# A change to a kernel

A Trainium2 kernel in raw Bass. Each change is traced through the code before it is run; then its result is given, and at the end why.

## The inputs

The reference program's inputs, by name, type and shape:

~~~text
x: float32 [32, 128, 256]
ctx_1024: float32 [32, 128, 256]
L0_attn_Wq: float32 [256, 256]
L0_attn_Wk: float32 [256, 256]
L0_attn_Wv: float32 [256, 256]
L0_attn_Wo: float32 [256, 256]
L0_xattn_Wi_w: float32 [8, 768]
L0_xattn_Wi_b: float32 [8]
L0_xattn_Wf_w: float32 [8, 768]
L0_xattn_Wf_b: float32 [8]
L0_xattn_gn_w: float32 [256]
L0_xattn_gn_b: float32 [256]
L0_ffn_router_w: float32 [256, 16]
L0_ffn_router_b: float32 [16]
L0_ffn_w1: float32 [16, 256, 512]
L0_ffn_b1: float32 [16, 512]
L0_ffn_w2: float32 [16, 512, 256]
L0_ffn_b2: float32 [16, 256]
~~~

## The kernel

This version passes the check below. Parts that the changes do not touch are left out, as marked.

~~~python
import concourse.bass as bass
import concourse.mybir as mybir
import numpy as np
from contextlib import ExitStack
F32 = mybir.dt.float32
F32R = mybir.dt.float32r
BF16 = mybir.dt.bfloat16
U32 = mybir.dt.uint32
I32 = mybir.dt.int32
ALU = mybir.AluOpType
ACT = mybir.ActivationFunctionType
AX = mybir.AxisListType
P = 128
SEQS, LEN, DIM = 32, 128, 256
CH = DIM // P
A_HEADS, X_HEADS = 16, 8
A_DH, X_DH = DIM // A_HEADS, DIM // X_HEADS
TOKENS = SEQS * LEN
EXPERTS, TOP_K, HID = 16, 4, 512
HC = HID // P
EPS = 1e-5
TAU = X_DH ** 0.5
MASKED = -1e30
ROWS = 256
BLOCKS = ROWS // P
REGION = TOKENS + ROWS
C_ROW = DIM + EXPERTS
PAY = C_ROW + 16
MAX_TILES = TOKENS * TOP_K // ROWS + EXPERTS
OUT_ROWS = TOKENS + ROWS
CROSS_LAGS = 8
NORMS = 2 + X_HEADS
GROUPS = X_DH + 1
C_ID, C_TRI, C_CAUSAL, C_BLOCK, C_TRIX, C_CENTRE, C_IOTA, C_BASE, C_THR, C_SEL, C_END = (
    0, 128, 256, 384, 512, 640, 768, 784, 800, 800 + 256, 800 + 256 + 16)
HL_ROWS = 104
def shape_constants():
# ... lines 38 to 47 left out
    c[:, C_THR:C_THR + 256] = np.tile(ROWS * np.r_[np.arange(1, 16), 10 ** 9], EXPERTS)
# ... lines 49 to 51 left out
    rows = np.arange(SEQS + BLOCKS, dtype=np.int32)[None, :] * P + np.arange(P, dtype=np.int32)[:, None]
    return c, rows
class Step:
    def __init__(self, sem, n=1):
        self.sem, self.n = sem, n
    def at(self, t, j=None):
        return self.n * t + (self.n if j is None else j)
def has(t):
    return not (isinstance(t, int) and t < 0)
def skewed(engine, items, lags, body):
    def peeled(i):
        body(i, i % 2, lambda lag: 0 <= i - lag < items, lambda lag: (i - lag) // 2)
    first, last = lags + 2 - lags % 2, items - items % 2
    for i in range(first):
        peeled(i)
    with engine.Fori(first // 2, last // 2) as k:
        for u in range(2):
            body(2 * k + u, u, lambda lag: True, lambda lag: k + (u - lag) // 2)
    for i in range(last, items + lags):
        peeled(i)
def decoder_layer(nc, x, ctx_t, w_qk_t, w_v_t, w_o_t, gate_w_t, gate_b, gn_w, gn_b,
                  router_w, router_b, w1, b1, w2, b2, consts, row_ids, out):
    stack = ExitStack()
    with stack:
        def sb(name, shape, dt=F32):
            return stack.enter_context(nc.sbuf_tensor(name, shape, dt))
        def step(name, n=1):
            return Step(stack.enter_context(nc.semaphore(name)), n)
        psum = stack.enter_context(nc.psum_tensor("psum", [P, 8, 512], F32))
        banks = [psum[:, i, :] for i in range(8)]
        routed = nc.dram_tensor("routed_rows", [EXPERTS * REGION, PAY], F32, kind="Internal").ap()
# ... lines 83 to 95 left out
        half = sb("half", [P, X_HEADS])
        eps = sb("eps", [P, X_HEADS])
        gate_bias = sb("gate_bias", [40, 1])
        minus_bias = sb("minus_bias", [X_HEADS, 1])
        gnw = sb("gnw", [P, DIM])
        gnb = sb("gnb", [P, DIM])
        rbias = sb("rbias", [P, EXPERTS])
        rw = sb("rw", [P, CH, EXPERTS])
        b2_sb = sb("b2_sb", [EXPERTS, DIM])
        b1_sb = sb("b1_sb", [P, EXPERTS, HC])
        gw = sb("gw", [P, 3 * CH, 2 * X_HEADS])
        gw_t = sb("gw_t", [P, 2 * CH, 40])
        wqk = sb("wqk", [P, CH, 2 * DIM])
        wv = sb("wv", [P, CH, DIM])
        wo = sb("wo", [P, CH, DIM])
        a_stat = sb("a_stat", [P, 2, 6])
        a_mv = sb("a_mv", [P, 2, 2])
        a_var = sb("a_var", [P, 2])
        a_rstd = sb("a_rstd", [P, 2])
        a_xn = sb("a_xn", [P, 2, DIM])
        a_xnt = sb("a_xnt", [P, CH, 2, P])
        a_qk = sb("a_qk", [P, 2, 2 * DIM])
        a_vt = sb("a_vt", [P, 2, CH, 2, P])
        a_z = sb("a_z", [P, 4, P])
        a_p = sb("a_p", [P, 4, P])
        a_pn = sb("a_pn", [P, 4, P])
        a_max = sb("a_max", [P, 4])
        a_neg = sb("a_neg", [P, 4])
        a_sum = sb("a_sum", [P, 4])
        a_inv = sb("a_inv", [P, 4])
        a_z2 = sb("a_z2", [P, CH, 2, P])
        ps_t, ps_qk, ps_av, ps_z, ps_z2, ps_o = banks[0], banks[1:3], banks[3], banks[4], banks[5], banks[6]
        ld_cst = step("ld_cst", 16)
        ld_sel = step("ld_sel", 16)
        ld_x = [step(f"ld_x{u}", 16) for u in range(2)]
        ld_wa = step("ld_wa", 48)
        ld_small = step("ld_small", 16 * 9)
        ld_b1 = step("ld_b1", 16)
        cst_ready = step("cst_ready", 2)
        a_stats = step("a_stats", 4)
        a_norm = step("a_norm", 2)
        a_ready = step("a_ready", 2)
        a_t = step("a_t")
        a_tc = step("a_tc")
        a_proj = step("a_proj", 2)
        a_projc = step("a_projc", 2)
        a_v = step("a_v")
        a_vc = step("a_vc")
        a_zz = step("a_zz")
        a_zm = step("a_zm", 3)
        a_e = step("a_e", 4)
        a_sc = step("a_sc", 2)
        a_pv = step("a_pv")
        a_pvc = step("a_pvc")
        a_o = step("a_o")
        a_res = step("a_res")
        PAIRS = SEQS // 2
# ... lines 153 to 264 left out
        w_tc = step("w_tc")
        init_mm = step("init_mm")
        init_add = step("init_add")
        args = step("args", 2)
        decay = step("decay", 2)
        weigh = step("weigh", 2)
        scatter = [step(f"scatter{u}", 16 * TOP_K) for u in range(2)]
        store = [step(f"store{u}", 16) for u in range(2)]
        trash_dma = step("trash_dma", 16)
        tiling = step("tiling")
        tail = step("tail", 16)
        w_in = sb("w_in", [P, 2, CH * HID + HC * DIM])
        W1N = CH * HID
        WN = CH * HID + HC * DIM
        parts = [sb(f"w_parts{k}", [P, WN], F32R)[:] for k in range(4)]
        xt_rows = sb("xt_rows", [P, BLOCKS, PAY])
        e_wt = sb("e_wt", [P, 2, BLOCKS, EXPERTS])
        e_id = sb("e_id", [P, 2, BLOCKS], U32)
        e_xh = sb("e_xh", [P, CH, ROWS], F32R)
        e_xl = sb("e_xl", [P, CH, ROWS], F32R)
        e_b1 = sb("e_b1", [P, HC])
        e_h = sb("e_h", [P, HC, ROWS])
        e_hh = sb("e_hh", [P, HC, ROWS], F32R)
        e_hl = sb("e_hl", [P, HC, ROWS], F32R)
        e_y = [sb(f"e_y{k}", [P, DIM]) for k in range(BLOCKS)]
        e_idx = sb("e_idx", [P, BLOCKS], U32)
        with nc.sbuf_tensor("res", [P, SEQS, DIM], F32) as res:
# ... lines 292 to 313 left out
        out_v = out[0:TOKENS, :].rearrange("(b t) d -> t b d", t=P)
        block = stack.enter_context(nc.Block())
        def tile_bounds(engine, four):
            return [0 if isinstance(four, int) and four + k == 0 else
                    engine.value_load(t_first[0:1, bass.ds(4 * four + k, 1)], min_val=k and 1, max_val=MAX_TILES)
                    for k in range(5)]
        def load_w(engine, e, u):
            engine.dma_start(w_in[:, u, 0:W1N].rearrange("p (c n) -> p c n", c=CH),
                             w1[bass.ds(e, 1)].rearrange("a (c p) n -> p (a c) n", p=P)).then_inc(ld_w[u].sem, 16)
            engine.dma_start(w_in[:, u, W1N:].rearrange("p (c n) -> p c n", c=HC),
                             w2[bass.ds(e, 1)].rearrange("a (c p) n -> p (a c) n", p=P)).then_inc(ld_w[u].sem, 16)
        def parity(i):
            return i % 2
        def seq(t):
            return res[:, bass.ds(t, 1), :].rearrange("p a d -> p (a d)")
        @block.sync
        def _(sp):
            sp.dma_start(cst[:], consts).then_inc(ld_cst.sem, 16)
            def load_x(p, u):
                sp.dma_start(res[:, bass.ds(2 * p, 2), :], x_v[:, bass.ds(2 * p, 2), :]).then_inc(ld_x[u].sem, 16)
            load_x(0, 0)
            load_x(1, 1)
            sp.dma_start(wqk[:], w_qk_t.rearrange("(c p) n -> p c n", p=P)).then_inc(ld_wa.sem, 16)
            sp.dma_start(wv[:], w_v_t.rearrange("(c p) n -> p c n", p=P)).then_inc(ld_wa.sem, 16)
            sp.dma_start(wo[:], w_o_t.rearrange("(c p) n -> p c n", p=P)).then_inc(ld_wa.sem, 16)
            with sp.Fori(1, PAIRS // 2) as k:
                for u in range(2):
# ... lines 341 to 344 left out
            for dst, src in ((gnb, gn_b), (gnw, gn_w), (rbias, router_b)):
                sp.dma_start(dst[:], src.rearrange("(a n) -> a n", a=1).to_broadcast([P, dst.shape[1]])
                             ).then_inc(ld_small.sem, 16)
            for row, at in ((0, X_HEADS), (32, 0)):
# ... lines 349 to 379 left out
            def write_tail(e):
                row = sp.value_load(t_end[0:1, bass.ds(e, 1)], min_val=0, max_val=(EXPERTS - 1) * REGION + TOKENS)
                if has(e - 1):
                    sp.wait_ge(tail.sem, tail.at(e - 1))
                sp.dma_start(routed[bass.ds(row, ROWS), :].rearrange("(k p) n -> p k n", p=P), pad[:]
                             ).then_inc(tail.sem, 16)
            def load_rows(i, e, row):
                sp.wait_ge(tail.sem, tail.at(e))
                if has(i - 1):
                    sp.wait_ge(rows_t.sem, rows_t.at(i - 1))
                if has(i - 1):
                    sp.wait_ge(rows_meta.sem, rows_meta.at(i - 1))
                sp.dma_start(xt_rows[:], routed[bass.ds(row, ROWS), :].rearrange("(k p) n -> p k n", p=P)
                             ).then_inc(ld_rows.sem, 16)
            def expert(e, first, end, tail_follows):
                if tail_follows:
                    write_tail(e + 1)
                def load(i):
                    load_rows(i, e, nc.s_assert_within(
                        (i - first) * ROWS + e * REGION, 0, EXPERTS * REGION - ROWS,
                        skip_runtime_bounds_check_because="an expert's tiles lie in its region"))
                load(first)
                with sp.If(end > first + 1):
                    with sp.Fori(first + 1, end) as i:
                        load(i)
            def four_experts(four, last):
                at = tile_bounds(sp, four)
                for u in range(4):
                    expert(4 * four + u, at[u], at[u + 1], tail_follows=not (last and u == 3))
# ... lines 409 to 419 left out
        def _(pool):
# ... lines 421 to 423 left out
            def attention(i, u, on, half_):
                if on(0):
                    pool.wait_ge(a_stats.sem, a_stats.at(i))
                    if has(i - 1):
                        pool.wait_ge(a_ready.sem, a_ready.at(i - 1))
                    pool.tensor_tensor(a_var[:], a_mv[:, :, 1], eps[:, 0:2], ALU.add).then_inc(a_norm.sem, 1)
                    pool.wait_ge(a_norm.sem, a_norm.at(i, 1))
                    pool.tensor_tensor(a_rstd[:], a_var[:], half[:, 0:2], ALU.pow).then_inc(a_norm.sem, 1)
            skewed(pool, PAIRS, 4, attention)
            pool.wait_ge(setup.sem, setup.at(0))
# ... lines 434 to 472 left out
            def add(i):
                pool.wait_ge(y_out.sem, y_out.at(i))
                pool.wait_ge(rows_meta.sem, rows_meta.at(i))
                pool.tensor_copy(e_idx[:], e_id[:, bass.ds(parity(i), 1)].rearrange("p a k -> p (a k)")
                                 ).then_inc(idx_out.sem, 1)
                pool.drain()
                for k in range(BLOCKS):
                    pool.indirect_dma_start(out, bass.IndirectOffsetOnAxis(ap=e_idx[:, k:k + 1], axis=0),
                                            e_y[k][:], None, compute_op=ALU.add).then_inc(added.sem, 16)
                pool.wait_ge(added.sem, added.at(i))
# ... lines 483 to 486 left out
        def _(dve):
# ... lines 488 to 496 left out
            dve.memset(n_half[:], -0.5)
            dve.memset(n_var[:], 1.0)
            dve.memset(n_mv[:], 1.0)
            dve.memset(gw_t[:], 0.0)
            dve.wait_ge(ld_cst.sem, ld_cst.at(0))
            dve.tensor_copy(ident_r[:], ident)
            dve.tensor_copy(causal_r[:], cst[:, C_CAUSAL:C_CAUSAL + P].rearrange("p (a j) -> p a j", a=1)
                            .to_broadcast([P, 4, P]))
            dve.tensor_copy(tri_before[:], cst[:, C_TRIX:C_TRIX + P])
            dve.tensor_copy(sel_r[:].rearrange("k (h j) -> k h j", j=P), cst[0:HL_ROWS, C_SEL:C_SEL + 2 * X_HEADS]
                            .rearrange("k (h a) -> k h a", a=1).to_broadcast([HL_ROWS, 2 * X_HEADS, P]))
            def attention(i, u, on, half_):
                if on(2):
                    dve.wait_ge(a_t.sem, a_t.at(i - 2))
                    if has(i - 3):
                        dve.wait_ge(a_v.sem, a_v.at(i - 3))
                    dve.tensor_copy(a_xnt[:].rearrange("p c b i -> p (c b i)"), ps_t[:, :]).then_inc(a_tc.sem, 1)
                if on(3):
                    dve.wait_ge(a_zz.sem, a_zz.at(i - 3))
                    if has(i - 4):
                        dve.wait_ge(a_e.sem, a_e.at(i - 4))
                    dve.scalar_tensor_tensor(a_z[:], ps_z[:, :].rearrange("p (k j) -> p k j", k=4), A_DH ** -0.5,
                                             block_mask.rearrange("p (a j) -> p a j", a=1).to_broadcast([P, 4, P]),
                                             ALU.mult, ALU.add).then_inc(a_zm.sem, 1)
                    dve.wait_ge(a_zm.sem, a_zm.at(i - 3, 1))
                    dve.tensor_reduce(a_max[:], a_z[:], AX.X, ALU.max).then_inc(a_zm.sem, 1)
                    dve.wait_ge(a_zm.sem, a_zm.at(i - 3, 2))
                    dve.tensor_scalar(a_neg[:], a_max[:], -1.0, None, ALU.mult).then_inc(a_zm.sem, 1)
                if on(4):
                    dve.wait_ge(a_o.sem, a_o.at(i - 4))
                    pair = res[:, bass.ds(2 * (i - 4), 2), :]
                    dve.tensor_tensor(pair, pair, ps_o[:, :].rearrange("p (b d) -> p b d", b=2),
                                      ALU.add).then_inc(a_res.sem, 1)
                if on(1):
                    dve.wait_ge(a_norm.sem, a_norm.at(i - 1))
                    if has(i - 2):
                        dve.wait_ge(a_t.sem, a_t.at(i - 2))
                    for b in range(2):
                        dve.tensor_scalar(a_xn[:, b], res[:, bass.ds(2 * (i - 1) + b, 1), :].rearrange(
                            "p a d -> p (a d)"), a_mv[:, b, 0:1], a_rstd[:, b:b + 1], ALU.subtract, ALU.mult
                            ).then_inc(a_ready.sem, 1)
                if on(0):
                    dve.wait_ge(ld_x[u].sem, ld_x[u].at(half_(0)))
                    if has(i - 1):
                        dve.wait_ge(a_norm.sem, a_norm.at(i - 1))
                    if has(i - 1):
                        dve.wait_ge(a_ready.sem, a_ready.at(i - 1))
                    for b in range(2):
                        dve.bn_stats(a_stat[:, b], res[:, 2 * i + b, :] if isinstance(i, int) else
                                     res[:, bass.ds(2 * i + b, 1), :].rearrange("p a d -> p (a d)")
                                     ).then_inc(a_stats.sem, 1)
                    dve.drain()
                    for b in range(2):
                        dve.bn_aggr(a_mv[:, b], a_stat[:, b]).then_inc(a_stats.sem, 1)
                if on(3):
                    dve.wait_ge(a_e.sem, a_e.at(i - 3))
                    if has(i - 4):
                        dve.wait_ge(a_pv.sem, a_pv.at(i - 4))
                    dve.reciprocal(a_inv[:], a_sum[:]).then_inc(a_sc.sem, 1)
                    dve.wait_ge(a_sc.sem, a_sc.at(i - 3, 1))
                    dve.tensor_tensor(a_pn[:], a_p[:], a_inv[:].rearrange("p (k a) -> p k a", a=1)
                                      .to_broadcast([P, 4, P]), ALU.mult).then_inc(a_sc.sem, 1)
            skewed(dve, PAIRS, 4, attention)
            def split_w(e, u, quarter):
                at = slice(quarter * WN // 4, (quarter + 1) * WN // 4)
                dve.wait_ge(w_hi_s.sem, w_hi_s.at(e, quarter + 1))
                dve.tensor_tensor(w_lo[u][:, at], w_in[:, u % 2, at], w_hi[u][:, at].bitcast(F32), ALU.subtract
                                  ).then_inc(w_lo_s.sem, 1)
            dve.wait_ge(ld_small.sem, ld_small.at(0))
            dve.tensor_scalar(minus_bias[:], gate_bias[0:X_HEADS], -1.0, None, ALU.mult)
            dve.drain()
            dve.drain()
            dve.tensor_copy(pad[:, :, C_ROW].bitcast(I32), rows_id[:, SEQS:SEQS + BLOCKS]).then_inc(setup.sem, 1)
            dve.drain().then_inc(setup.sem, 1)
            for column, at in ((0, X_HEADS), (32, 0)):
                heads_, out_ = slice(at, at + X_HEADS), slice(column, column + X_HEADS)
                dve.tensor_copy(gw_t[:, 0:CH, out_], gw[:, 0:CH, heads_])
                dve.tensor_tensor(gw_t[:, CH:, out_], gw[:, CH:2 * CH, heads_], gw[:, 2 * CH:3 * CH, heads_], ALU.add)
            dve.drain().then_inc(setup.sem, 1)
            dve.tensor_copy(r_base[:], cst[:, C_BASE:C_BASE + EXPERTS]).then_inc(setup.sem, 1)
            dve.drain()
            def cross(i, u, on, half_):
# ... lines 579 to 626 left out
                if on(5):
# ... lines 628 to 630 left out
                    dve.drain()
                    with nc.allow_low_precision(reason="zeros and ones"):
                        dve.tensor_reduce(r_maskb[:], r_hot[:].rearrange("p k e -> p e k"), AX.X, ALU.add
                                          ).then_inc(masks.sem, 1)
# ... lines 635 to 665 left out
                if on(1):
# ... lines 667 to 669 left out
                    if has(i - 3):
                        dve.wait_ge(maxt.sem, maxt.at(i - 3))
                    dve.tensor_tensor(x_m[32:40, v], x_am[32:40, :], x_ncs[32:40, :], ALU.subtract
                                      ).then_inc(row_max.sem, 1)
                if on(7):
                    dve.wait_ge(init_mm.sem, init_mm.at(i - 7))
                    if on(1):
                        dve.wait_ge(v_tc.sem, v_tc.at(i - 1))
                    if not (isinstance(i, int) and i < 9):
                        dve.wait_ge(store[v].sem, store[v].at(half_(7) - 1))
                    dve.tensor_tensor(o_init[:, v], ps_init, seq(i - 7), ALU.add).then_inc(init_add.sem, 1)
# ... lines 681 to 695 left out
                dve.drain()
                if isinstance(i, int) and i < 8:
                    split_w(i // 4, i // 4, i % 4)
            skewed(dve, SEQS, CROSS_LAGS, cross)
            dve.tensor_tensor(t_cnt[:], r_base[:], cst[:, C_BASE:C_BASE + EXPERTS], ALU.subtract)
            dve.tensor_copy(t_end[:], r_base[:])
            dve.drain()
# ... lines 703 to 712 left out
            def meta(i):
                dve.wait_ge(ld_rows.sem, ld_rows.at(i))
                if has(i - 2):
                    dve.wait_ge(idx_out.sem, idx_out.at(i - 2))
                    dve.wait_ge(y_out.sem, y_out.at(i - 2))
                dve.tensor_copy(e_wt[:, bass.ds(parity(i), 1)].rearrange("p a k e -> p (a k) e"),
                                xt_rows[:, :, DIM:C_ROW])
                dve.tensor_copy(e_id[:, bass.ds(parity(i), 1)].rearrange("p a k -> p (a k)"),
                                xt_rows[:, :, C_ROW].bitcast(U32)).then_inc(rows_meta.sem, 1)
            def rows(i):
                dve.wait_ge(rows_hi.sem, rows_hi.at(i))
                dve.tensor_tensor(e_xl[:], ps_x, e_xh[:].bitcast(F32), ALU.subtract).then_inc(rows_lo.sem, 1)
            def tile(i, e, split=None):
                for m in range(HC):
                    if split and m < HC - 1:
                        split_w(*split, m)
                    if m == HC - 1:
                        meta(i + 1)
                    dve.wait_ge(gelu[m].sem, gelu[m].at(i))
                    if has(i - 1):
                        dve.wait_ge(down.sem, down.at(i - 1))
                    dve.tensor_tensor(e_hl[:, m], e_h[:, m], e_hh[:, m].bitcast(F32), ALU.subtract
                                      ).then_inc(h_lo[m].sem, 1)
                rows(i + 1)
                if split:
                    split_w(*split, 3)
                dve.wait_ge(down.sem, down.at(i))
                if has(i - 1):
                    dve.wait_ge(added.sem, added.at(i - 1))
                for k in range(BLOCKS):
                    dve.tensor_scalar(e_y[k][:], ps_y[k], e_wt[:, bass.ds(parity(i), 1), k, bass.ds(e, 1)].rearrange(
                        "p a b -> p (a b)"), None, ALU.mult).then_inc(y_out.sem, 1)
            def expert(e, u, first, end, splits):
                tile(first, e, (e + 2, (u + 2) % 4) if splits else None)
                with dve.If(end > first + 1):
                    with dve.Fori(first + 1, end) as i:
                        tile(i, e)
            meta(0)
            rows(0)
            def four_experts(four, last):
                at = tile_bounds(dve, four)
                for u in range(4):
                    expert(4 * four + u, u, at[u], at[u + 1], splits=not last or u < 2)
            four_experts(0, False)
            with dve.Fori(1, EXPERTS // 4 - 1) as four:
                four_experts(four, False)
            four_experts(EXPERTS // 4 - 1, True)
        @block.scalar
        def _(act):
            act.preload_act_table_set("natural_log_exp_and_others")
            def attention(i, u, on, half_):
                if on(3):
                    act.wait_ge(a_zm.sem, a_zm.at(i - 3))
                    if has(i - 4):
                        act.wait_ge(a_sc.sem, a_sc.at(i - 4))
                    for k in range(4):
                        act.activation(a_p[:, k], a_z[:, k], ACT.Exp, bias=a_neg[:, k:k + 1],
                                       accum_out=a_sum[:, k:k + 1]).then_inc(a_e.sem, 1)
                if on(2):
                    if has(i - 3):
                        act.wait_ge(a_zz.sem, a_zz.at(i - 3))
                    for b in range(2):
                        act.wait_ge(a_proj.sem, a_proj.at(i - 2, b + 1))
                        act.copy(a_qk[:, b], ps_qk[b][:, :]).then_inc(a_projc.sem, 1)
                    act.wait_ge(a_v.sem, a_v.at(i - 2))
                    if has(i - 4):
                        act.wait_ge(a_pv.sem, a_pv.at(i - 4))
                    act.copy(a_vt[:, u].rearrange("p c b i -> p (c b i)"), ps_av).then_inc(a_vc.sem, 1)
                if on(3):
                    act.wait_ge(a_pv.sem, a_pv.at(i - 3))
                    if has(i - 4):
                        act.wait_ge(a_o.sem, a_o.at(i - 4))
                    act.copy(a_z2[:].rearrange("p c b i -> p (c b i)"), ps_z2[:, :]).then_inc(a_pvc.sem, 1)
            skewed(act, PAIRS, 4, attention)
            def split_w(e, u, half_of_e, quarters=range(4)):
                act.wait_ge(ld_w[u % 2].sem, ld_w[u % 2].at(half_of_e))
                for quarter in quarters:
                    at = slice(quarter * WN // 4, (quarter + 1) * WN // 4)
                    act.copy(w_hi[u][:, at], w_in[:, u % 2, at]).then_inc(w_hi_s.sem, 1)
            def refill(e, u):
                act.wait_ge(w_lo_s.sem, w_lo_s.at(e))
                load_w(act, e + 2, u % 2)
            act.wait_ge(setup.sem, setup.at(0))
            def cross(i, u, on, half_):
                v = (u + 1) % 2
# ... lines 798 to 805 left out
                if on(1):
# ... lines 807 to 809 left out
                    if has(i - 3):
                        act.wait_ge(scores.sem, scores.at(i - 3))
                        act.wait_ge(gates.sem, gates.at(i - 3))
                    act.copy(x_qt[:, v], ps_qt).then_inc(q_tc.sem, 1)
                if on(5):
                    act.wait_ge(rx_t.sem, rx_t.at(i - 5))
                    if has(i - 6):
                        act.wait_ge(logits.sem, logits.at(i - 6))
                    act.copy(r_xt[:], ps_xt).then_inc(rx_tc.sem, 1)
                if on(2):
                    for k in range(2):
# ... lines 821 to 843 left out
                if on(6):
                    act.wait_ge(w_t.sem, w_t.at(i - 6))
                    if has(i - 7):
                        act.wait_ge(init_mm.sem, init_mm.at(i - 7))
                    act.copy(r_ct[:], ps_ct).then_inc(w_tc.sem, 1)
                if on(1):
                    act.wait_ge(a_run.sem, a_run.at(i - 1))
                    if has(i - 3):
                        act.wait_ge(args.sem, args.at(i - 3))
                    act.copy(x_hl[0:40, v], x_am[:]).then_inc(a_high.sem, 1)
                if on(0):
                    act.wait_ge(mean_r.sem, mean_r.at(i))
# ... lines 856 to 859 left out
                if on(4):
                    act.wait_ge(mean_r.sem, mean_r.at(i))
                    if not (isinstance(i, int) and i < 6):
                        act.wait_ge(scatter[u].sem, scatter[u].at(half_(4) - 1))
                    act.activation(pay[:, u, 0:DIM], seq(i - 4), ACT.Identity, bias=n_mr[:, 1:2], scale=n_rstd[:, 1:2]
                                   ).then_inc(ln3_x.sem, 1)
                if isinstance(i, int) and i < 8:
                    split_w(i // 4, i // 4, 0, [i % 4])
                if isinstance(i, int) and i == 9:
                    refill(0, 0)
                    refill(1, 1)
            skewed(act, SEQS, CROSS_LAGS, cross)
            def rows(i):
                act.wait_ge(rows_t.sem, rows_t.at(i))
                if has(i - 1):
                    act.wait_ge(up[HC - 1].sem, up[HC - 1].at(i - 1))
                act.copy(e_xh[:], ps_x).then_inc(rows_hi.sem, 1)
            def tile(i):
                for m in range(HC):
                    act.wait_ge(up[m].sem, up[m].at(i))
                    if has(i - 1):
                        act.wait_ge(h_lo[m].sem, h_lo[m].at(i - 1))
                        act.wait_ge(down.sem, down.at(i - 1))
                    act.activation(e_h[:, m], ps_hid[m], ACT.Gelu, bias=e_b1[:, m:m + 1])
                    act.activation(e_hh[:, m], ps_hid[m], ACT.Gelu, bias=e_b1[:, m:m + 1]
                                   ).then_inc(gelu[m].sem, 1)
                rows(i + 1)
            def expert(e, u, half_, first, end, splits, loads):
                if splits:
                    split_w(e + 2, (u + 2) % 4, half_ + 1)
                act.drain()
                act.copy(e_b1[:], b1_sb[:, bass.ds(e, 1)].rearrange("p a m -> p (a m)"))
                act.drain()
                tile(first)
                if loads:
                    refill(e + 2, u)
                with act.If(end > first + 1):
                    with act.Fori(first + 1, end) as i:
                        tile(i)
            act.wait_ge(ld_b1.sem, ld_b1.at(0))
            act.wait_ge(init_add.sem, init_add.at(SEQS - 1))
            act.wait_ge(tiling.sem, tiling.at(0))
            rows(0)
            def four_experts(four, last):
                at = tile_bounds(act, four)
                for u in range(4):
                    expert(4 * four + u, u, 2 * four + u // 2, at[u], at[u + 1], splits=not last or u < 2,
                           loads=not last)
            four_experts(0, False)
            with act.Fori(1, EXPERTS // 4 - 1) as four:
                four_experts(four, False)
            four_experts(EXPERTS // 4 - 1, True)
        @block.tensor
        def _(pe):
            pe.wait_ge(ld_cst.sem, ld_cst.at(0))
            pe.wait_ge(ld_wa.sem, ld_wa.at(0))
            def attention(i, u, on, half_):
                if on(2):
                    pe.wait_ge(a_ready.sem, a_ready.at(i - 2))
                    if has(i - 3):
                        pe.wait_ge(a_tc.sem, a_tc.at(i - 3))
                    for c in range(CH):
                        for b in range(2):
                            mm = pe.transpose(ps_t[:, (2 * c + b) * P:(2 * c + b + 1) * P],
                                              a_xn[:, b, c * P:(c + 1) * P], ident)
                    mm.then_inc(a_t.sem, 1)
                if on(3):
                    pe.wait_ge(a_projc.sem, a_projc.at(i - 3))
                    if has(i - 4):
                        pe.wait_ge(a_zm.sem, a_zm.at(i - 4))
                    for b in range(2):
                        for c in range(CH):
                            mm = pe.matmul(ps_z[:, (2 * b + c) * P:(2 * b + c + 1) * P],
                                           a_qk[:, b, DIM + c * P:DIM + (c + 1) * P],
                                           a_qk[:, b, c * P:(c + 1) * P], start=True, stop=True)
                    mm.then_inc(a_zz.sem, 1)
                if on(4):
                    pe.wait_ge(a_pvc.sem, a_pvc.at(i - 4))
                    if has(i - 5):
                        pe.wait_ge(a_res.sem, a_res.at(i - 5))
                    for b in range(2):
                        for c in range(CH):
                            mm = pe.matmul(ps_o[:, b * DIM:(b + 1) * DIM], a_z2[:, c, b], wo[:, c],
                                           start=(c == 0), stop=(c == CH - 1))
                    mm.then_inc(a_o.sem, 1)
                if on(2):
                    pe.wait_ge(a_tc.sem, a_tc.at(i - 2))
                    for b in range(2):
                        if has(i - 3):
                            pe.wait_ge(a_projc.sem, a_projc.at(i - 3, b + 1))
                        for c in range(CH):
                            mm = pe.matmul(ps_qk[b][:, :], a_xnt[:, c, b], wqk[:, c], start=(c == 0), stop=(c == 1))
                        mm.then_inc(a_proj.sem, 1)
                    if has(i - 3):
                        pe.wait_ge(a_vc.sem, a_vc.at(i - 3))
                    for m in range(CH):
                        for c in range(CH):
                            mm = pe.matmul(ps_av[:, m * 2 * P:(m + 1) * 2 * P], wv[:, c, m * P:(m + 1) * P],
                                           a_xnt[:, c].rearrange("p b i -> p (b i)"), start=(c == 0), stop=(c == 1))
                    mm.then_inc(a_v.sem, 1)
                if on(3):
                    pe.wait_ge(a_sc.sem, a_sc.at(i - 3))
                    pe.wait_ge(a_vc.sem, a_vc.at(i - 3))
                    if has(i - 4):
                        pe.wait_ge(a_pvc.sem, a_pvc.at(i - 4))
                    for c in range(CH):
                        for b in range(2):
                            mm = pe.matmul(ps_z2[:, (2 * c + b) * P:(2 * c + b + 1) * P], a_pn[:, 2 * b + c],
                                           a_vt[:, (u + 1) % 2, c, b], start=True, stop=True)
                    mm.then_inc(a_pv.sem, 1)
            skewed(pe, PAIRS, 4, attention)
# ... lines 971 to 973 left out
            if has(PAIRS - 1):
                pe.wait_ge(a_pvc.sem, a_pvc.at(PAIRS - 1))
            def cross(i, u, on, half_):
                v = (u + 1) % 2
# ... lines 978 to 993 left out
                def decay_args(k):
                    pe.wait_ge(a_scan.sem, a_scan.at(i - 2))
                    if has(i - 3):
                        pe.wait_ge(decay.sem, decay.at(i - 3, k + 1))
                    pe.matmul(ps_arg[k], ident_r[:], causal_r[:].rearrange("p h i -> p (h i)"),
                              start=True, stop=False)
                    pe.matmul(ps_arg[k], x_hl[:, u], sel_a[:, k * 4 * P:(k + 1) * 4 * P], start=False, stop=False)
                    for h in range(4):
                        mm = pe.matmul(ps_arg[k][:, h * P:(h + 1) * P], sel_max[:, 4 * k + h], x_hl[:, u],
                                       start=False, stop=(h == 3))
                    mm.then_inc(args.sem, 1)
# ... lines 1005 to 1015 left out
                if on(1):
# ... lines 1017 to 1020 left out
                    if on(5):
                        pe.wait_ge(logits_b.sem, logits_b.at(i - 5))
                    for n, a in enumerate([x_qt[:, v, c] for c in range(CH)] + [c_t[:, v, c] for c in range(CH)]):
                        mm = pe.matmul(ps_gates, gw_t[:, n], a, start=(n == 0), stop=(n == 3))
                    mm.then_inc(gates.sem, 1)
                if on(7):
# ... lines 1027 to 1029 left out
                    if on(5):
                        pe.wait_ge(rx_tc.sem, rx_tc.at(i - 5))
                    pe.matmul(ps_init, r_ct[:], b2_sb[:], start=True, stop=True).then_inc(init_mm.sem, 1)
                if on(1):
                    if on(5):
                        pe.wait_ge(rx_tc.sem, rx_tc.at(i - 5))
                    for c in range(CH):
                        mm = pe.matmul(ps_v[:, c * P:(c + 1) * P], c_t[:, v, c], centre, start=True, stop=True)
                    mm.then_inc(v_mm.sem, 1)
                def heads_and_scores(n):
# ... lines 1040 to 1045 left out
                    for h in (2 * n, 2 * n + 1):
                        if on(2):
                            mm = pe.matmul(ps_h[u][:, h], x_c[:, h], v_c[:, u, h], start=True, stop=True)
                            if h == X_HEADS - 1:
                                mm.then_inc(heads.sem, 1)
                        if on(1):
                            mm = pe.matmul(ps_s[:, h], c_x[:, v, h // 4, h % 4], x_qt[:, v, h // 4],
                                           start=True, stop=True)
                            if h % 4 == 3:
                                mm.then_inc(scores.sem, 1)
# ... lines 1056 to 1071 left out
                if on(5):
                    pe.wait_ge(masks.sem, masks.at(i - 5))
                    if on(1):
                        pe.wait_ge(a_read.sem, a_read.at(i - 1))
                    else:
                        pe.wait_ge(logits_b.sem, logits_b.at(i - 5))
                    if on(6):
                        pe.wait_ge(w_tc.sem, w_tc.at(i - 6))
                    pe.matmul(ps_pos, tri_before[:], r_maskb[:], start=True, stop=True)
                    pe.matmul(ps_tot, ones_bf[:], r_maskb[:], start=True, stop=True).then_inc(place.sem, 1)
                heads_and_scores(3)
                if on(2):
                    pe.transpose(ps_mt[u], x_m[32:40, u], cst[32:40, C_ID + 32:C_ID + 40]).then_inc(maxt.sem, 1)
            skewed(pe, SEQS, CROSS_LAGS, cross)
            def turn(i):
                pe.wait_ge(ld_rows.sem, ld_rows.at(i))
                if has(i - 1):
                    pe.wait_ge(rows_lo.sem, rows_lo.at(i - 1))
                for c in range(CH):
                    for k in range(BLOCKS):
                        mm = pe.transpose(ps_x[:, c, k * P:(k + 1) * P], xt_rows[:, k, c * P:(c + 1) * P], ident)
                mm.then_inc(rows_t.sem, 1)
            def products(out_, pairs, first, last):
                todo = [p for (ah, al), (bh, bl) in pairs for p in ((ah, bh), (ah, bl), (al, bh))]
                for n, (a, b) in enumerate(todo):
                    mm = pe.matmul(out_, a, b, start=(first and n == 0), stop=(last and n == len(todo) - 1))
                return mm
            def tile(i, e, u):
                def w_up(c, m):
                    at = slice(c * HID + m * P, c * HID + (m + 1) * P)
                    return w_hi[u][:, at], w_lo[u][:, at]
                def w_down(m):
                    at = slice(W1N + m * DIM, W1N + (m + 1) * DIM)
                    return w_hi[u][:, at], w_lo[u][:, at]
                def up_(m):
                    if has(i - 1):
                        pe.wait_ge(gelu[m].sem, gelu[m].at(i - 1))
                    products(ps_hid[m], [(w_up(c, m), (e_xh[:, c], e_xl[:, c])) for c in range(CH)],
                             True, True).then_inc(up[m].sem, 1)
                def down_(m):
                    pe.wait_ge(h_lo[m].sem, h_lo[m].at(i))
                    for k in range(BLOCKS):
                        at = slice(k * P, (k + 1) * P)
                        mm = products(ps_y[k], [((e_hh[:, m, at], e_hl[:, m, at]), w_down(m))],
                                      m == 0, m == HC - 1)
                    return mm
                pe.wait_ge(w_lo_s.sem, w_lo_s.at(e))
                pe.wait_ge(rows_lo.sem, rows_lo.at(i))
                for m in range(HC):
                    up_(m)
                turn(i + 1)
                if has(i - 1):
                    pe.wait_ge(y_out.sem, y_out.at(i - 1))
                for m in range(HC - 1):
                    down_(m)
                down_(HC - 1).then_inc(down.sem, 1)
            def expert(e, u, first, end):
                tile(first, e, u)
                with pe.If(end > first + 1):
                    with pe.Fori(first + 1, end) as i:
                        tile(i, e, u)
            pe.wait_ge(tiling.sem, tiling.at(0))
            turn(0)
            def four_experts(four):
                at = tile_bounds(pe, four)
                for u in range(4):
                    expert(4 * four + u, u, at[u], at[u + 1])
# ... lines 1139 to 1141 left out
def kernel(x, ctx_1024, L0_attn_Wq, L0_attn_Wk, L0_attn_Wv, L0_attn_Wo, L0_xattn_Wi_w, L0_xattn_Wi_b,
# ... lines 1143 to 1161 left out
    for name, a in arrays.items():
        ins[name] = np.ascontiguousarray(a)
        args.append(nc.dram_tensor(name, ins[name].shape, mybir.dt.from_np(ins[name].dtype),
                                   kind="ExternalInput").ap())
    args.append(nc.dram_tensor("out_rows", (OUT_ROWS, DIM), F32, kind="ExternalOutput").ap())
    decoder_layer(nc, *args)
    r = run_bass_kernel_spmd(nc, [ins], core_ids=[0])
    return r.results[0]["out_rows"][0:TOKENS].reshape(SEQS, LEN, DIM)
~~~

## The check

Each version is built for the chip and then run in the instruction-level simulator with its race detector on. The run must end, and the outputs must be finite and agree with the reference within bounds. A version can fail by a data race, a semaphore race, a deadlock, NaN or inf, wrong values, a read of memory that it has not written, or a refusal by the build. The simulator fills memory that was never written with NaN and refuses most reads of bytes that still belong to an earlier tile.

## Change 1, to the kernel above

~~~diff
--- before.py
+++ after.py
@@ -105,25 +105,6 @@
         b1_sb = sb("b1_sb", [P, EXPERTS, HC])
         gw = sb("gw", [P, 3 * CH, 2 * X_HEADS])
         gw_t = sb("gw_t", [P, 2 * CH, 40])
-        wqk = sb("wqk", [P, CH, 2 * DIM])
-        wv = sb("wv", [P, CH, DIM])
-        wo = sb("wo", [P, CH, DIM])
-        a_stat = sb("a_stat", [P, 2, 6])
-        a_mv = sb("a_mv", [P, 2, 2])
-        a_var = sb("a_var", [P, 2])
-        a_rstd = sb("a_rstd", [P, 2])
-        a_xn = sb("a_xn", [P, 2, DIM])
-        a_xnt = sb("a_xnt", [P, CH, 2, P])
-        a_qk = sb("a_qk", [P, 2, 2 * DIM])
-        a_vt = sb("a_vt", [P, 2, CH, 2, P])
-        a_z = sb("a_z", [P, 4, P])
-        a_p = sb("a_p", [P, 4, P])
-        a_pn = sb("a_pn", [P, 4, P])
-        a_max = sb("a_max", [P, 4])
-        a_neg = sb("a_neg", [P, 4])
-        a_sum = sb("a_sum", [P, 4])
-        a_inv = sb("a_inv", [P, 4])
-        a_z2 = sb("a_z2", [P, CH, 2, P])
         ps_t, ps_qk, ps_av, ps_z, ps_z2, ps_o = banks[0], banks[1:3], banks[3], banks[4], banks[5], banks[6]
         ld_cst = step("ld_cst", 16)
         ld_sel = step("ld_sel", 16)
@@ -136,6 +117,10 @@
         a_norm = step("a_norm", 2)
         a_ready = step("a_ready", 2)
         a_t = step("a_t")
+        wa_hi = step("wa_hi", 3)
+        wa_lo = step("wa_lo", 3)
+        a_th = step("a_th")
+        a_pvh = step("a_pvh")
         a_tc = step("a_tc")
         a_proj = step("a_proj", 2)
         a_projc = step("a_projc", 2)
@@ -274,6 +259,32 @@
         tiling = step("tiling")
         tail = step("tail", 16)
         w_in = sb("w_in", [P, 2, CH * HID + HC * DIM])
+        attention_memory = ExitStack()
+        def sb_a(name, shape, dt=F32):
+            return attention_memory.enter_context(nc.sbuf_tensor(name, shape, dt))
+        wqk = sb_a("wqk", [P, CH, 2 * DIM])
+        wv = sb_a("wv", [P, CH, DIM])
+        wo = sb_a("wo", [P, CH, DIM])
+        a_stat = sb_a("a_stat", [P, 2, 6])
+        a_mv = sb_a("a_mv", [P, 2, 2])
+        a_var = sb_a("a_var", [P, 2])
+        a_rstd = sb_a("a_rstd", [P, 2])
+        a_xn = sb_a("a_xn", [P, 2, DIM])
+        wqk_hi, wqk_lo = (sb_a(f"wqk_{part}", [P, CH, 2 * DIM], F32R) for part in ("hi", "lo"))
+        wv_hi, wv_lo = (sb_a(f"wv_{part}", [P, CH, DIM], F32R) for part in ("hi", "lo"))
+        wo_hi, wo_lo = (sb_a(f"wo_{part}", [P, CH, DIM], F32R) for part in ("hi", "lo"))
+        a_xh, a_xl = (sb_a(f"a_x{part}", [P, CH, 2, P], F32R) for part in ("hi", "lo"))
+        a_qk = sb_a("a_qk", [P, 2, 2 * DIM])
+        a_vt = sb_a("a_vt", [P, 2, CH, 2, P])
+        a_z = sb_a("a_z", [P, 4, P])
+        a_p = sb_a("a_p", [P, 4, P])
+        a_pn = sb_a("a_pn", [P, 4, P])
+        a_max = sb_a("a_max", [P, 4])
+        a_neg = sb_a("a_neg", [P, 4])
+        a_sum = sb_a("a_sum", [P, 4])
+        a_inv = sb_a("a_inv", [P, 4])
+        a_zh, a_zl = (sb_a(f"a_z2{part}", [P, CH, 2, P], F32R) for part in ("hi", "lo"))
+        attention_memory.close()
         W1N = CH * HID
         WN = CH * HID + HC * DIM
         parts = [sb(f"w_parts{k}", [P, WN], F32R)[:] for k in range(4)]
@@ -506,11 +517,20 @@
             dve.tensor_copy(sel_r[:].rearrange("k (h j) -> k h j", j=P), cst[0:HL_ROWS, C_SEL:C_SEL + 2 * X_HEADS]
                             .rearrange("k (h a) -> k h a", a=1).to_broadcast([HL_ROWS, 2 * X_HEADS, P]))
             def attention(i, u, on, half_):
+                if on(4):
+                    dve.wait_ge(a_pvh.sem, a_pvh.at(i - 4))
+                    if has(i - 5):
+                        dve.wait_ge(a_o.sem, a_o.at(i - 5))
+                    dve.tensor_tensor(a_zl[:].rearrange("p c b i -> p (c b i)"), ps_z2[:, :],
+                                      a_zh[:].bitcast(F32).rearrange("p c b i -> p (c b i)"), ALU.subtract
+                                      ).then_inc(a_pvc.sem, 1)
                 if on(2):
-                    dve.wait_ge(a_t.sem, a_t.at(i - 2))
+                    dve.wait_ge(a_th.sem, a_th.at(i - 2))
                     if has(i - 3):
                         dve.wait_ge(a_v.sem, a_v.at(i - 3))
-                    dve.tensor_copy(a_xnt[:].rearrange("p c b i -> p (c b i)"), ps_t[:, :]).then_inc(a_tc.sem, 1)
+                    dve.tensor_tensor(a_xl[:].rearrange("p c b i -> p (c b i)"), ps_t[:, :],
+                                      a_xh[:].bitcast(F32).rearrange("p c b i -> p (c b i)"), ALU.subtract
+                                      ).then_inc(a_tc.sem, 1)
                 if on(3):
                     dve.wait_ge(a_zz.sem, a_zz.at(i - 3))
                     if has(i - 4):
@@ -556,6 +576,13 @@
                     dve.wait_ge(a_sc.sem, a_sc.at(i - 3, 1))
                     dve.tensor_tensor(a_pn[:], a_p[:], a_inv[:].rearrange("p (k a) -> p k a", a=1)
                                       .to_broadcast([P, 4, P]), ALU.mult).then_inc(a_sc.sem, 1)
+                if isinstance(i, int) and i in (1, 2):
+                    split_wa(i - 1)
+            def split_wa(i):
+                for k in ((0, 1) if i == 0 else (2,)):
+                    dve.wait_ge(wa_hi.sem, wa_hi.at(0, k + 1))
+                    w, hi, lo = ((wqk, wqk_hi, wqk_lo), (wv, wv_hi, wv_lo), (wo, wo_hi, wo_lo))[k]
+                    dve.tensor_tensor(lo[:], w[:], hi[:].bitcast(F32), ALU.subtract).then_inc(wa_lo.sem, 1)
             skewed(dve, PAIRS, 4, attention)
             def split_w(e, u, quarter):
                 at = slice(quarter * WN // 4, (quarter + 1) * WN // 4)
@@ -760,7 +787,15 @@
         @block.scalar
         def _(act):
             act.preload_act_table_set("natural_log_exp_and_others")
+            act.wait_ge(ld_wa.sem, ld_wa.at(0))
+            for w, hi in ((wqk, wqk_hi), (wv, wv_hi), (wo, wo_hi)):
+                act.copy(hi[:], w[:]).then_inc(wa_hi.sem, 1)
             def attention(i, u, on, half_):
+                if on(2):
+                    act.wait_ge(a_t.sem, a_t.at(i - 2))
+                    if has(i - 3):
+                        act.wait_ge(a_v.sem, a_v.at(i - 3))
+                    act.copy(a_xh[:].rearrange("p c b i -> p (c b i)"), ps_t[:, :]).then_inc(a_th.sem, 1)
                 if on(3):
                     act.wait_ge(a_zm.sem, a_zm.at(i - 3))
                     if has(i - 4):
@@ -782,7 +817,7 @@
                     act.wait_ge(a_pv.sem, a_pv.at(i - 3))
                     if has(i - 4):
                         act.wait_ge(a_o.sem, a_o.at(i - 4))
-                    act.copy(a_z2[:].rearrange("p c b i -> p (c b i)"), ps_z2[:, :]).then_inc(a_pvc.sem, 1)
+                    act.copy(a_zh[:].rearrange("p c b i -> p (c b i)"), ps_z2[:, :]).then_inc(a_pvh.sem, 1)
             skewed(act, PAIRS, 4, attention)
             def split_w(e, u, half_of_e, quarters=range(4)):
                 act.wait_ge(ld_w[u % 2].sem, ld_w[u % 2].at(half_of_e))
@@ -912,7 +947,11 @@
         @block.tensor
         def _(pe):
             pe.wait_ge(ld_cst.sem, ld_cst.at(0))
-            pe.wait_ge(ld_wa.sem, ld_wa.at(0))
+            def products(out_, pairs, first, last):
+                todo = [p for (ah, al), (bh, bl) in pairs for p in ((ah, bh), (ah, bl), (al, bh))]
+                for n, (a, b) in enumerate(todo):
+                    mm = pe.matmul(out_, a, b, start=(first and n == 0), stop=(last and n == len(todo) - 1))
+                return mm
             def attention(i, u, on, half_):
                 if on(2):
                     pe.wait_ge(a_ready.sem, a_ready.at(i - 2))
@@ -938,24 +977,26 @@
                     if has(i - 5):
                         pe.wait_ge(a_res.sem, a_res.at(i - 5))
                     for b in range(2):
-                        for c in range(CH):
-                            mm = pe.matmul(ps_o[:, b * DIM:(b + 1) * DIM], a_z2[:, c, b], wo[:, c],
-                                           start=(c == 0), stop=(c == CH - 1))
+                        mm = products(ps_o[:, b * DIM:(b + 1) * DIM], [
+                            ((a_zh[:, c, b], a_zl[:, c, b]), (wo_hi[:, c], wo_lo[:, c])) for c in range(CH)], True, True)
                     mm.then_inc(a_o.sem, 1)
                 if on(2):
                     pe.wait_ge(a_tc.sem, a_tc.at(i - 2))
+                    if isinstance(i, int) and i < 6:
+                        pe.wait_ge(wa_lo.sem, wa_lo.at(0))
                     for b in range(2):
                         if has(i - 3):
                             pe.wait_ge(a_projc.sem, a_projc.at(i - 3, b + 1))
-                        for c in range(CH):
-                            mm = pe.matmul(ps_qk[b][:, :], a_xnt[:, c, b], wqk[:, c], start=(c == 0), stop=(c == 1))
-                        mm.then_inc(a_proj.sem, 1)
+                        products(ps_qk[b][:, :], [((a_xh[:, c, b], a_xl[:, c, b]), (wqk_hi[:, c], wqk_lo[:, c]))
+                                                  for c in range(CH)], True, True).then_inc(a_proj.sem, 1)
                     if has(i - 3):
                         pe.wait_ge(a_vc.sem, a_vc.at(i - 3))
                     for m in range(CH):
-                        for c in range(CH):
-                            mm = pe.matmul(ps_av[:, m * 2 * P:(m + 1) * 2 * P], wv[:, c, m * P:(m + 1) * P],
-                                           a_xnt[:, c].rearrange("p b i -> p (b i)"), start=(c == 0), stop=(c == 1))
+                        at = slice(m * P, (m + 1) * P)
+                        mm = products(ps_av[:, m * 2 * P:(m + 1) * 2 * P], [
+                            ((wv_hi[:, c, at], wv_lo[:, c, at]), (a_xh[:, c].rearrange("p b i -> p (b i)"),
+                                                                  a_xl[:, c].rearrange("p b i -> p (b i)")))
+                            for c in range(CH)], True, True)
                     mm.then_inc(a_v.sem, 1)
                 if on(3):
                     pe.wait_ge(a_sc.sem, a_sc.at(i - 3))
@@ -1091,11 +1132,6 @@
                     for k in range(BLOCKS):
                         mm = pe.transpose(ps_x[:, c, k * P:(k + 1) * P], xt_rows[:, k, c * P:(c + 1) * P], ident)
                 mm.then_inc(rows_t.sem, 1)
-            def products(out_, pairs, first, last):
-                todo = [p for (ah, al), (bh, bl) in pairs for p in ((ah, bh), (ah, bl), (al, bh))]
-                for n, (a, b) in enumerate(todo):
-                    mm = pe.matmul(out_, a, b, start=(first and n == 0), stop=(last and n == len(todo) - 1))
-                return mm
             def tile(i, e, u):
                 def w_up(c, m):
                     at = slice(c * HID + m * P, c * HID + (m + 1) * P)
~~~

### Trace

1. The hunks in order.
- Nineteen attention buffers leave their early allocation.
- Semaphores `wa_hi`, `wa_lo` (3 per use), `a_th` and `a_pvh` (1 per use) are added.
- After `w_in`, a nested `ExitStack` allocates the attention buffers again. It adds F32R hi/lo pairs for `wqk`, `wv`, `wo`, for `a_xnt` (now `a_xh`, `a_xl`) and for `a_z2` (now `a_zh`, `a_zl`). It closes before `parts`.
- DVE writes `a_zl` from `ps_z2` and `a_xl` from `ps_t`, and calls a new `split_wa`.
- ACT copies weights to hi, `ps_t` to `a_xh` and `ps_z2` to `a_zh`.
- PE loses its `ld_wa` wait, gains `wa_lo`, and uses `products`, whose definition moves up.

2. Layout, in bytes per partition from the start of the nested stack: `wqk`, `wv`, `wo` 8192; four small statistics 80; `a_xn` 2048; hi/lo weights 16384; `a_xh`, `a_xl` 4096; `a_qk` 4096; `a_vt` 4096; `a_z`, `a_p`, `a_pn` 6144; four vectors 64; `a_zh`, `a_zl` 4096. The sum is 49296. What is allocated afterwards: WN = 1024 + 1024 = 2048, so `parts` take 32768; `xt_rows` 2304; `e_wt` 256; `e_id` 16; `e_xh`, `e_xl` 4096; `e_b1` 16; `e_h`, `e_hh`, `e_hl` 12288. That reaches 51744 before `e_y`. Attention memory therefore overlaps `parts` through `e_hl`, and ends below `e_y` and `res`, which starts above 53000. `res` receives `load_x` early, so this gap matters, and it exists. Net space shrinks against separate buffers.

3. Can an expert buffer be written while attention still reads those bytes? The first printed writer is ACT's `split_w(i // 4, i // 4, 0, [i % 4])` at cross i = 0. Before cross stands `act.wait_ge(setup.sem, setup.at(0))`. The printed `setup` increments are on DVE after `skewed(dve, PAIRS, 4, attention)`, `ld_small` and two drains. DVE's last trip, i = 19, waits `a_o.at(15)`, which is value 16. On PE, the matmul carrying `a_o` for pair 15 is issued after `a_pv` for pair 15 (trip 18), and the Trainium skill's TensorE page states that matmuls start and complete in program order. So all PE reads of weights, `a_xh`, `a_xl`, `a_zh` and `a_vt` are over. Pool's `a_rstd` write was consumed through `a_norm`. DVE reads precede the drains. Even the first printed `setup` increment follows all of this, so the wait suffices if the left-out constant of `setup` reaches that increment. DVE's `split_w` comes later through `w_hi_s`.

4. Other writers into the overlap: `xt_rows` is filled by `load_rows`, which waits on `tail` and belongs to the expert phase; `e_xh` is written by ACT after `init_add`; `e_hh` after that. `load_w` fills `w_in`, which lies outside. Some memsets and pool setup lines are left out and are not guessed at.

5. Weight split. ACT: `act.wait_ge(ld_wa.sem, ld_wa.at(0))` waits 48, so all three loads have landed, and three copies bring `wa_hi` to 3. DVE at i = 1 waits 1 and 2 and writes `wqk_lo`, `wv_lo`; at i = 2 it waits 3 and writes `wo_lo`. `skewed` has first = 6, so i = 1 and 2 are integers, and `split_wa` is defined before `skewed` runs. PE at i = 2 waits `wa_lo` ≥ 3 before its first product. The removed PE `ld_wa` wait covered only weights, now read by ACT (direct wait) and DVE (through `wa_hi`). PE reads only hi and lo, covered by `wa_lo`.

6. Could PE at i = 2 and DVE at i = 2 wait on each other? DVE needs `a_th` for pair 0, from ACT, from PE's `a_t` for pair 0, issued before PE's `wa_lo` wait. The other DVE waits there are `a_norm`, `a_t`, `a_ready` and `ld_x`. None depends on a projection, so `wa_lo` reaches 3.

7. `ps_t` and the x pair. ACT: `act.wait_ge(a_t.sem, a_t.at(i - 2))`, then `a_v.at(i - 3)`, writes `a_xh`, increments `a_th`. DVE waits `a_th` and reads the same bank after ACT, so no bank collision. PE rewrites `ps_t` only after `a_tc.at(i - 3)`, which follows both reads. Is `a_xh` overwritten while DVE still subtracts? `a_v(i - 3)` is preceded on PE by the wait for `a_tc(i - 3)`, so the old subtraction is finished.

8. `ps_z2` and the z2 pair. ACT at trip i writes `a_zh` for pair i-3, and DVE at trip i+1 reads bank and `a_zh` after `a_pvh`, raising `a_pvc`. PE's next write to `ps_z2` waits `a_pvc.at(i - 4)`, so ACT and DVE are both done. ACT's overwrite of `a_zh` waits `a_o.at(i - 4)`, which itself follows `a_pvc(i - 4)`. `a_zl` is rewritten after `a_o.at(i - 5)`. The wait after attention, `a_pvc.at(PAIRS - 1)`, now means DVE has also left the bank; DVE's trip 19 raises it to 16.

9. Middle trip, i = 8, for a cycle. PE: transpose pair 6 (needs `a_ready` 6 and `a_tc` 5, trip 7), z pair 5 (`a_projc` 5, trip 7), o pair 4 needing `a_pvc` 4. DVE opens trip 8 with pair 4, needing `a_pvh` 4 from ACT's trip 7, whose `a_pv` 4 ended PE's trip 7. ACT opens trip 8 with `a_t` 6 and `a_v` 5, both available. DVE then does pair 6 on `a_th` 6, pair 5 on `a_zz` 5, and the residual on `a_o` 4. PE projects on `a_tc` 6. ACT's exp needs `a_zm` 5, DVE's reciprocal needs `a_e` 5, PE's last block needs `a_sc` 5, and ACT's last needs `a_pv` 5. Every arrow goes forward. At i = 4, `has(-1)` skips `a_o`; trips 16 to 19 drain the same way.

10. Operand legality. Each DVE subtract takes one PSUM input and one SBUF input, or two SBUF inputs starting at partition 0. F32R output from a subtract and `bitcast(F32)` appear already in `rows`. Matmul widths are 512 for `wqk_hi`, 256 for `wo` and `wv`, each at most one bank. Both operands of every product are F32R.

11. Accumulation and values. `products(..., True, True)` has six matmuls per group: start on the first, stop on the last. `ps_o` and `ps_av` hold two groups in one bank, run one after the other, so the second `first_mm` clears bits only after the first sum is final. Three terms hi·hi, hi·lo, lo·hi drop only lo·lo. PE still computes x·W, with `a_zh` and `wv_hi` stationary as before.

12. Names: every printed use of `a_xnt` and `a_z2` is replaced; `products` is defined once, ahead of `tile`, with the same body. Parts of cross are left out, and nothing printed there names the moved buffers.

13. Weighing: no step leaves an open fault. The riskiest new access is ACT's first `w_hi` write over old attention memory, closed by `act.wait_ge(setup.sem, setup.at(0))` behind DVE's `a_o` wait. Remaining doubt lies in unseen early writers of the shared bytes. The forecast is that the version passes.

Verdict before the run: it passes the check (chance of passing: 84 in 100).

### Result

The version passed the check.

## Why change 1 passed

A near version deadlocked:

~~~text
DeadlockException: Deadlock detected!
simulate(): machine quiescent with 13 timeline(s) still parked — deadlock:
  Core 0: DVE waits for ACT, ACT waits for DVE.
  The program has branches, so an instruction said to be still to come may never run.
  Core 0: DVE is stuck at I-1757 (EventSemaphore, just before kernel.py:531): a_th (Sem114) is 1 and must be >= 2. ACT I-5209 (TensorCopy, kernel.py:805) would add 1, but comes 5 instructions after I-5203, where ACT is stuck; 6 more instructions would add to it.
[cut]
~~~

From that version to this one:

~~~diff
--- before.py
+++ after.py
@@ -792,4 +792,9 @@
                 act.copy(hi[:], w[:]).then_inc(wa_hi.sem, 1)
             def attention(i, u, on, half_):
+                if on(2):
+                    act.wait_ge(a_t.sem, a_t.at(i - 2))
+                    if has(i - 3):
+                        act.wait_ge(a_v.sem, a_v.at(i - 3))
+                    act.copy(a_xh[:].rearrange("p c b i -> p (c b i)"), ps_t[:, :]).then_inc(a_th.sem, 1)
                 if on(3):
                     act.wait_ge(a_zm.sem, a_zm.at(i - 3))
@@ -800,8 +805,4 @@
                                        accum_out=a_sum[:, k:k + 1]).then_inc(a_e.sem, 1)
                 if on(2):
-                    act.wait_ge(a_t.sem, a_t.at(i - 2))
-                    if has(i - 3):
-                        act.wait_ge(a_v.sem, a_v.at(i - 3))
-                    act.copy(a_xh[:].rearrange("p c b i -> p (c b i)"), ps_t[:, :]).then_inc(a_th.sem, 1)
                     if has(i - 3):
                         act.wait_ge(a_zz.sem, a_zz.at(i - 3))
~~~

The easiest place to break is trip 3, where ACT and DVE each need the other. DVE runs `dve.wait_ge(a_th.sem, a_th.at(i - 2))` for pair 1 before its `on(3)` block, which makes `a_zm` for pair 0. ACT makes `a_th` for pair 1, and its exponentials wait with `act.wait_ge(a_zm.sem, a_zm.at(i - 3))`.

In this version ACT's `a_xh` copy opens the body. It waits only on `a_t` 1 and `a_v` 0, which PE can supply without ACT's trip-3 exponentials. `a_th` therefore reaches 2, DVE goes on to finish `a_zm`, and the exponentials follow.

The near version placed the same copy after the exponentials. Its message has DVE stuck because `a_th (Sem114) is 1 and must be >= 2`, while the ACT instruction that would add 1, I-5209, lies behind I-5203 where ACT is stuck. The printed part does not name ACT's semaphore; by the code it is likely `a_zm`. The two listings differ only in where the copy stands.

The rule comes from the code and the message: each engine stops at its own wait, so a wait placed before a producer must not depend on that producer. The kernel before the change had no such crossing, since its DVE copy waited on `a_t` straight from PE.

On a chip. No chip run of this version is shown, and a pass in the simulator leaves that open.

The trace in hindsight. The forecast was right. Step 9 decided it: on trip 8 it puts ACT's `a_xh` copy first and finds every arrow forward, and the near version's message confirms that this order matters. It never singled that position out; step 13 ranks the first `w_hi` write as riskiest.

Step 6 is incomplete where it says "The other DVE waits there are `a_norm`, `a_t`, `a_ready` and `ld_x`": `split_wa(1)` at i = 2 also waits for `wa_hi` 3, which step 5 had covered.

The totals 49296 and 51744 recount correctly. Steps 3 and 4 rested partly on left-out setup lines and early writers; the pass settles that doubt for the simulator only.

To carry over. When a copy is split into a high part on one engine and a low part on another, check within one trip of the pipelined loop that the new producer does not stand behind a wait on something the consumer makes only after its own new wait.
